# A change to a kernel

A Trainium2 kernel in raw Bass. Each change is traced through the code before it is run; then its result is given, and at the end why.

## The inputs

From the reference program:

~~~python
kernel_name = 'mk_conv_seq_d1_conv_nchw256_3f3193'
_drawn_inputs = setup_inputs
def setup_inputs(seed: int = 0):
    np.random.seed(seed)
    _w = jnp.asarray
    def _rec_inputs():
        import jax
        import jax.numpy as jnp
        _gk = jax.random.key(seed)
        x = -0.0002023 + 1 * jax.random.normal(jax.random.fold_in(_gk, 1), (32, 256, 28, 28), jnp.float32)
        return x
    x = _rec_inputs()
    def _L0_conv_setup():
        import jax, jax.numpy as jnp
        import numpy as np
        KH = KW = 9
        PAD = KH // 2
        NUM_LEVELS = 2
        ANG_LEVELS = 6
        FACBASE = 2
        NBINS = NUM_LEVELS * ANG_LEVELS
        BH, BW = (4, 3)
        EPS = 1e-05
        DN = ('NCHW', 'OIHW', 'NCHW')
        def _logpolar_masks():
            masks = np.zeros((NBINS, 1, KH, KW), np.float32)
            cy, cx = (KH // 2, KW // 2)
            two_pi = 2.0 * np.pi
            for i in range(KH):
                for j in range(KW):
                    dy, dx = (i - cy, j - cx)
                    r = np.hypot(dy, dx)
                    if r < 1.0:
                        continue
                    lev = int(np.floor(np.log(r) / np.log(FACBASE)))
                    lev = min(max(lev, 0), NUM_LEVELS - 1)
                    th = np.arctan2(dy, dx) % two_pi
                    ang = min(int(th / (two_pi / ANG_LEVELS)), ANG_LEVELS - 1)
                    masks[lev * ANG_LEVELS + ang, 0, i, j] = 1.0
            cnt = masks.sum(axis=(1, 2, 3), keepdims=True)
            return masks / np.maximum(cnt, 1.0)
        _MASKS = _logpolar_masks()
        def log_pooling(x):
            B, C, H, W = x.shape
            k = jnp.asarray(_MASKS, dtype=x.dtype)
            y = jax.lax.conv_general_dilated(x.reshape(B * C, 1, H, W), k, (1, 1), [(PAD, PAD), (PAD, PAD)], dimension_numbers=DN)
            y = y.reshape(B, C, BH, BW, H, W)
            y = y.transpose(0, 1, 4, 2, 5, 3)
            return y.reshape(B, C, BH * H, BW * W)
        key = jax.random.key(seed)
        ks = jax.random.split(key, 4)
        B, C, H, W = (32, 256, 28, 28)
        return {'x': jax.random.normal(ks[0], (B, C, H, W), jnp.float32), 'w_conv1': jax.random.normal(ks[1], (C, C, BH, BW), jnp.float32) * 0.02, 'w_center': jax.random.normal(ks[2], (C, C, 1, 1), jnp.float32) * 0.05, 'b_center': jax.random.normal(ks[3], (C,), jnp.float32) * 0.01, 'gamma': jnp.ones((C,), jnp.float32), 'beta': jnp.zeros((C,), jnp.float32)}
    _L0_conv_all = _L0_conv_setup()
    _L0_conv_in = {k: v for k, v in _L0_conv_all.items() if k in ('w_conv1', 'w_center', 'b_center', 'gamma', 'beta', )}
    del _L0_conv_all
    return {
        "x": x,
        "L0_conv_w_conv1": _L0_conv_in["w_conv1"],
        "L0_conv_w_center": _L0_conv_in["w_center"],
        "L0_conv_b_center": _L0_conv_in["b_center"],
        "L0_conv_gamma": _L0_conv_in["gamma"],
        "L0_conv_beta": _L0_conv_in["beta"],
    }
def setup_inputs(seed=0):
    import zlib
    import numpy as np
    out = dict(_drawn_inputs(seed))
    spreads = {'L0_conv_gamma': (1.0, 0.2), 'L0_conv_beta': (0.0, 0.1)}
    factors = {}
    for name, (base, spread) in spreads.items():
        noise = np.random.default_rng([zlib.crc32(name.encode()), seed]).standard_normal(out[name].shape)
        drawn = base * np.exp(spread * noise) if base else spread * noise
        out[name] = jnp.asarray(drawn.astype(out[name].dtype))
    for name, factor in factors.items():
        out[name] = (out[name] * factor).astype(out[name].dtype)
    return out
~~~

## The kernel

This version passes the check below.

~~~python
from contextlib import ExitStack
import concourse.bass as bass
import numpy as np
from concourse import mybir
def conv_bn_relu_program(nc, x, x_wide, w_raw, w_side, b_center, gamma, beta, out, y_dram):
    F32 = mybir.dt.float32
    F32R = mybir.dt.float32r
    ALU = mybir.AluOpType
    ACT = mybir.ActivationFunctionType
    AXIS_X = mybir.AxisListType.X
    IMAGES, P, CH, W, H = x.shape
    EDGE, RIM = 2, 4
    TALL_PITCH = H + 2 * RIM
    CHANNELS = P * CH
    HW = H * W
    U = W // 2
    HALF = U * H
    EPS = 1e-5
    SHORTER = HALF - U
    TALL = H + 2
    RAW_A, RAW_C, RAW_D, RAW_F, RAW_MID, RAW_OUTER = 0, 1, 2, 3, 4, 7
    RAW = 13
    TAP_M1, TAP_M2, TAP_C, TAP_D, TAP_F, TAP_A, TAP_OUTER = 0, 3, 6, 7, 8, 9, 10
    TAPS = 16
    INNER_TAPS = TAP_OUTER
    GROUPS = [(TAP_M1, TAP_C, None, 0.25), (TAP_C, TAP_D, RAW_C, 1.0), (TAP_D, TAP_F, RAW_D, 0.5),
              (TAP_F, TAP_A, RAW_F, -1.0), (TAP_A, TAP_OUTER, RAW_A, -0.5),
              (TAP_OUTER, TAP_OUTER + 2, RAW_OUTER, 1.0 / 14),
              (TAP_OUTER + 2, TAPS, RAW_OUTER + 2, 1.0 / 11)]
    M_GROUP, INNER_GROUPS, FIRST_OUTER_GROUP = 1, 5, 6
    PAIRS = 3
    PAIR_PLACES = [[(1, 0), (0, 0)], [(1, 0), (0, 0)], [(0, 2), (0, 0)]]
    PAIR_SHAPE = [(U - 1, H), (U - 1, H), (U, H - 2)]
    HALF_PLANE = (U - 1) * H
    assert HALF_PLANE == U * (H - 2)
    PAIR = 4 * HALF_PLANE
    ROW3_H, ROW3V_H = H + 4, H + 5
    EDGES = 4
    ROW3_AT, ROW3V_AT = 3, 2
    ROW2_H = ENDS_H = TALL_PITCH
    X_PAD = (W + 2) * H
    BANK = 512
    MBANK = 2 * CH
    ctx = ExitStack()
    with ctx:
        def sb(name, size, dt=F32):
            return ctx.enter_context(nc.sbuf_tensor(name, [P, size], dt))
        def sem(name):
            return ctx.enter_context(nc.semaphore(name))
        def view(buf, first, *dims):
            whole = buf[:, :]
            return bass.AP(whole.tensor, whole.offset + first, [list(whole.ap[0]), *map(list, dims)])
        start_of, end_of, used = {}, {}, [0]
        with ExitStack() as phase1:
            def reused(name, size, dt=F32):
                size = -(-size // 8) * 8
                start_of[name] = used[0]
                used[0] += size
                end_of[name] = used[0]
                return phase1.enter_context(nc.sbuf_tensor(name, [P, size], dt))
            w_stage = reused("w_stage", CH * RAW * CHANNELS)
            spare = reused("spare", 10 * CH * HW - CH * RAW * CHANNELS)
            w_first = reused("w_first", 2 * INNER_TAPS * CHANNELS, F32R)
            w_first_outer = reused("w_first_outer", 2 * (TAPS - INNER_TAPS) * CHANNELS, F32R)
            d03 = reused("d03", ROW3_H * (W + 3) + EDGES)
            row2 = reused("row2", (W + 3) * ROW2_H)
            ends = reused("ends", W * ENDS_H)
            INNER = 6 * HALF
            inner_split = reused("inner_split", 2 * INNER, F32R)
            w_inner = reused("w_inner", 2 * INNER_TAPS * CHANNELS, F32R)
            pooled_split = reused("pooled_split", PAIRS * 2 * PAIR, F32R)
            w_outer = reused("w_outer", 2 * (TAPS - INNER_TAPS) * CHANNELS, F32R)
        PLACE = CH * HW
        PART = 16 * PLACE
        assert PART <= start_of["inner_split"]
        phase2 = sb("phase2", PART)
        phase2_rest = sb("phase2_rest", used[0] - PART)
        def reused_view(first, *dims):
            if first < PART:
                return view(phase2, first, *dims)
            return view(phase2_rest, first - PART, *dims)
        x_pad = sb("x_pad", CH * X_PAD + 2 * H)
        y_stage = sb("y_stage", CH * HW)
        unread = sb("unread", HW)
        D1, D2, VD, SD = 0, HALF, 2 * HALF, 4 * HALF
        INNER_LOW = start_of["inner_split"] + INNER
        POOLED_LOW = start_of["pooled_split"] + PAIR
        def row3(first, *dims):
            return view(d03, ROW3_AT + first, *dims)
        def row3v(first, *dims):
            return reused_view(start_of["pooled_split"] + ROW3V_AT + first, *dims)
        def d_edges():
            return view(d03, 0, (TALL, 2 * U), (TALL - 1, 2))
        def row3v_edges():
            return row3v(-ROW3V_AT, (ROW3V_H, W + 3), (1, EDGES))
        def w_part(c, lo, tap):
            if tap < INNER_TAPS:
                return (w_first, w_inner)[c], (lo * INNER_TAPS + tap) * CHANNELS
            return (w_first_outer, w_outer)[c], (lo * (TAPS - INNER_TAPS) + tap - INNER_TAPS) * CHANNELS
        def w_sums(c, first, n):
            return view((y_stage, spare)[c], first * CHANNELS, (1, n * CHANNELS))
        LAST = IMAGES - 1
        PLACES = used[0] // PLACE
        SLOTS = 1 + PLACES // 2
        assert IMAGES % SLOTS == 0
        ROUNDS = IMAGES // SLOTS
        def places_within(name):
            return end_of[name] // PLACE
        AFTER_STAGE = places_within("spare")
        AFTER_FIRST_INNER = places_within("w_first")
        AFTER_FIRST = places_within("w_first_outer")
        AFTER_SUMS = places_within("ends")
        AFTER_INNER = places_within("w_inner")
        AFTER_PAIR = (start_of["pooled_split"] + 2 * 2 * PAIR) // PLACE
        ALL_PLACES = 2 * (SLOTS - 1)
        def tail_image(round_, d):
            turn = SLOTS * round_ + d
            return {0: LAST, 1: LAST - 1, LAST: 0}.get(turn, turn - 1)
        def y_place(image, first, *dims):
            if isinstance(image, int) and image == LAST - 1:
                return view(phase2, first, *dims)
            return view(y_stage, first, *dims)
        def y_slot(d):
            return y_stage[:, :] if d == 0 else reused_view(2 * (d - 1) * PLACE, (1, PLACE))
        def x_slot(d, o):
            if d == 0:
                return view(x_pad, o * X_PAD + 2 * H, (1, HW))
            return reused_view((2 * d - 1) * PLACE + o * HW, (1, HW))
        def x_slot_whole(d):
            if d == 0:
                return view(x_pad, 2 * H, (X_PAD, CH), (1, HW))
            return reused_view((2 * d - 1) * PLACE, (HW, CH), (1, HW))
        minus_pivot = sb("minus_pivot", CH)
        sums = sb("sums", 2 * CH * IMAGES)
        totals = sb("totals", 2 * CH)
        square = sb("square", CH)
        mean = sb("mean", CH)
        bias = sb("bias", CH)
        gam = sb("gam", CH)
        bet = sb("bet", CH)
        var = sb("var", CH)
        std = sb("std", CH)
        rstd = sb("rstd", CH)
        newton = sb("newton", CH)
        bn_scale = sb("bn_scale", CH)
        bn_shift = sb("bn_shift", CH)
        acc = ctx.enter_context(nc.psum_tensor("acc", [P, 8 * BANK], F32))
        params_loaded = sem("params_loaded")
        w_loaded = [[sem(f"w_loaded{c}{part}") for part in range(2)] for c in range(CH)]
        w_plus_ready = sem("w_plus_ready")
        w_sums_ready = sem("w_sums_ready")
        w_moved = sem("w_moved")
        w_hi_ready = sem("w_hi_ready")
        w_lo_ready = sem("w_lo_ready")
        zeroed = sem("zeroed")
        warmed_up = sem("warmed_up")
        x_loaded = [sem(f"x_loaded{c}") for c in range(CH)]
        d_ready = sem("d_ready")
        v_ready = sem("v_ready")
        inner_hi_ready = sem("inner_hi_ready")
        inner_lo_ready = sem("inner_lo_ready")
        row2_begun = sem("row2_begun")
        row2_ready = sem("row2_ready")
        ends_begun = sem("ends_begun")
        sum_turns = sem("sum_turns")
        row3_ready = sem("row3_ready")
        row3v_ready = sem("row3v_ready")
        box4_ready = sem("box4_ready")
        box3_ready = sem("box3_ready")
        ends_ready = sem("ends_ready")
        pooled_ready = sem("pooled_ready")
        pooled_hi_ready = sem("pooled_hi_ready")
        pooled_lo_ready = sem("pooled_lo_ready")
        m_done = sem("m_done")
        inner_done = sem("inner_done")
        pooled_done = sem("pooled_done")
        m_copied = sem("m_copied")
        middle_summed = sem("middle_summed")
        middle_taken = sem("middle_taken")
        y_ready = sem("y_ready")
        y_saved = sem("y_saved")
        pivot_ready = sem("pivot_ready")
        y_measured = sem("y_measured")
        bn_chain = sem("bn_chain")
        var_ready = sem("var_ready")
        std_ready = sem("std_ready")
        bn_ready = sem("bn_ready")
        tail_loaded = [sem(f"tail_loaded{d}") for d in range(SLOTS)]
        tail_x_loaded = [sem(f"tail_x_loaded{d}") for d in range(SLOTS)]
        scaled = sem("scaled")
        relu_done = sem("relu_done")
        stored = [sem(f"stored{d}") for d in range(SLOTS)]
        WARM_UP = 70
        KINDS = 2
        MOMENTS = KINDS * CH
        FREE = 1
        def wait_from_one(engine, semaphore, count):
            if isinstance(count, int) and count <= 0:
                return
            engine.wait_ge(semaphore, count)
        block = ctx.enter_context(nc.Block())
        ZEROED = 9
        @block.gpsimd
        def _(pool):
            n = 0
            for edge in (std[:, :], pooled_split[:, 2 * PAIR:2 * PAIR + HALF], row2[:, :], ends[:, :],
                         x_pad[:, 0:2 * H], x_pad[:, X_PAD:X_PAD + 2 * H], x_pad[:, CH * X_PAD:], d_edges(), row3v_edges()):
                if edge.dtype == F32R:
                    edge = edge.bitcast(F32)
                nc.gpsimd.memset(edge, 0.0).then_inc(zeroed, 1)
                n += 1
            assert n == ZEROED
            def add_from(image, c, buf, first_column, n_columns):
                return pool.dma_start(view(buf, 0, (1, n_columns * TALL_PITCH)),
                                      x_wide[bass.ds(image, 1), :, c, bass.ds(
                                          (first_column + EDGE) * TALL_PITCH, n_columns * TALL_PITCH)]
                                      .rearrange("n p f -> p (n f)"), accum_op=ALU.add)
            def wait_first(semaphore, count):
                pool.wait_ge(semaphore, count)
                nc.gpsimd.sem_inc(sum_turns, 1)
            def image_sums(image):
                for c in range(CH):
                    s = CH * image + c
                    wait_first(row2_begun, s + 1)
                    add_from(image, c, row2, -1, W + 3).then_inc(row2_ready, 16)
                    wait_first(ends_begun, s + 1)
                    add_from(image, c, ends, 2, W).then_inc(ends_ready, 16)
                    if isinstance(image, int) and c == 0:
                        sum_weights()
            def sum_weights():
                parts = [w_side[:, k, :] for k in range(3)]
                parts += 2 * [w_raw[:, 1, RAW_MID:RAW_MID + 3, :].rearrange("p k o -> p (k o)")]
                pool.dma_start(w_sums(1, 0, 3), parts[0]).then_inc(w_plus_ready, 16)
                for k in range(1, len(parts)):
                    wait_first(w_plus_ready, 16 * k)
                    pool.dma_start(w_sums(1, 0, 3), parts[k], accum_op=ALU.add).then_inc(w_plus_ready, 16)
            image_sums(0)
            with pool.Fori(1, IMAGES) as image:
                image_sums(image)
            for round_ in range(1, ROUNDS):
                for d in range(SLOTS):
                    pool.wait_ge(stored[d], 16 * round_)
                    pool.dma_start(x_slot_whole(d), x[tail_image(round_, d)].rearrange("p c w h -> p c (w h)"))\
                        .then_inc(tail_x_loaded[d], 16)
        @block.sync
        def _(sp):
            def load_x(image, c):
                sp.dma_start(view(x_pad, c * X_PAD + 2 * H, (1, HW)),
                             x[bass.ds(image, 1), :, c].rearrange("n p w h -> p (n w h)"))\
                    .then_inc(x_loaded[c], 16)
            def load_weights(c, part):
                first, end = ((0, RAW_OUTER), (RAW_OUTER, RAW))[part]
                sp.dma_start(view(w_stage, (c * RAW + first) * CHANNELS, (1, (end - first) * CHANNELS)),
                             w_raw[:, c, first:end, :].rearrange("p k o -> p (k o)"))\
                    .then_inc(w_loaded[c][part], 16)
            def image_steps(image, first=False, last=False):
                for c in range(CH):
                    if not last:
                        sp.wait_ge(row3_ready, CH * image + c + 1)
                        sp.wait_ge(v_ready, CH * image + c + 1)
                        sp.wait_ge(ends_begun, CH * image + c + 1)
                        load_x(image + 1, c)
                    if c == 0 and not first and not last:
                        sp.wait_ge(y_ready, CH * image + FREE)
                        sp.dma_start(y_dram[bass.ds(image - 1, 1)].rearrange("n p f -> p (n f)"),
                                     y_stage[:, :]).then_inc(y_saved, 16)
            def load_tail_y(round_, d):
                sp.dma_start(y_slot(d), y_dram[tail_image(round_, d)]).then_inc(tail_loaded[d], 16)
            def load_tail_x(round_, d):
                sp.dma_start(x_slot_whole(d), x[tail_image(round_, d)].rearrange("p c w h -> p c (w h)"))\
                    .then_inc(tail_loaded[d], 16)
            def load_places(first, end):
                for k in range(max(first, 1), min(end, ALL_PLACES)):
                    (load_tail_x if k % 2 else load_tail_y)(0, 1 + k // 2)
            load_x(0, 0)
            load_weights(0, 0)
            sp.wait_ge(row2_ready, 16)
            load_weights(0, 1)
            load_x(0, 1)
            load_weights(1, 0)
            load_weights(1, 1)
            for dst, src in ((bias, b_center), (gam, gamma), (bet, beta)):
                sp.dma_start(dst[:, :], src).then_inc(params_loaded, 16)
            image_steps(0, first=True)
            with sp.Fori(1, LAST - 2) as image:
                image_steps(image)
            image_steps(LAST - 2)
            sp.wait_ge(w_lo_ready, CH * len(GROUPS))
            sp.wait_ge(y_saved, 16 * (LAST - 3))
            load_places(1, 2)
            image_steps(LAST - 1)
            load_places(2, 9)
            image_steps(LAST, last=True)
            sp.wait_ge(y_saved, 16 * (LAST - 1))
            load_places(9, AFTER_STAGE)
            sp.wait_ge(inner_done, CH * IMAGES - 1)
            load_places(AFTER_STAGE, AFTER_FIRST_INNER)
            sp.wait_ge(pooled_done, PAIRS * (CH * IMAGES - 1))
            load_places(AFTER_FIRST_INNER, AFTER_FIRST)
            sp.wait_ge(inner_lo_ready, 2 * CH * IMAGES)
            sp.wait_ge(pooled_ready, PAIRS * CH * IMAGES)
            load_places(AFTER_FIRST, AFTER_SUMS)
            sp.wait_ge(inner_done, CH * IMAGES)
            load_places(AFTER_SUMS, AFTER_INNER)
            sp.wait_ge(pooled_done, PAIRS * CH * IMAGES - 1)
            load_places(AFTER_INNER, AFTER_PAIR)
            sp.wait_ge(pooled_done, PAIRS * CH * IMAGES)
            load_places(AFTER_PAIR, ALL_PLACES)
            for round_ in range(1, ROUNDS):
                for d in range(SLOTS):
                    sp.wait_ge(stored[d], 16 * round_)
                    load_tail_y(round_, d)
            for d in range(SLOTS):
                sp.wait_ge(stored[d], 16 * ROUNDS)
        @block.scalar
        def _(act):
            def split_weights(c, groups):
                for g in groups:
                    a, b, raw, factor = GROUPS[g]
                    if raw is None:
                        act.wait_ge(w_sums_ready, c + 1)
                        source = w_sums(c, 0, b - a)
                    else:
                        act.wait_ge(w_loaded[c][raw >= RAW_OUTER], 16)
                        source = view(w_stage, (c * RAW + raw) * CHANNELS, (1, (b - a) * CHANNELS))
                    dst, at = w_part(c, 0, a)
                    nc.scalar.activation(view(dst, at, (1, (b - a) * CHANNELS)), source, ACT.Copy,
                                         scale=factor).then_inc(w_hi_ready, 1)
            def split_inner(s):
                act.wait_ge(v_ready, s + 1)
                nc.scalar.activation(view(inner_split, 0, (1, SD)), reused_view(INNER_LOW, (1, SD)), ACT.Copy)\
                    .then_inc(inner_hi_ready, 1)
                nc.scalar.activation(view(inner_split, SD, (HALF, 2), (H, U), (1, H)),
                                     view(d03, 2, (U * TALL - 2, 2), (TALL, U), (1, H)), ACT.Copy)\
                    .then_inc(inner_hi_ready, 1)
            def begin_sum(image, c, buf, n_columns, begun):
                act.wait_ge(x_loaded[c], 16 * (image + 1))
                nc.scalar.activation(view(buf, RIM, (TALL_PITCH, n_columns), (1, H)),
                                     view(x_pad, c * X_PAD, (H, n_columns), (1, H)), ACT.Copy).then_inc(begun, 1)
            def begin_row2(image, c):
                begin_sum(image, c, row2, W + 3, row2_begun)
            def begin_ends(image, c):
                begin_sum(image, c, ends, W, ends_begun)
            def split_pooled(s, j):
                act.wait_ge(pooled_ready, PAIRS * s + j + 1)
                nc.scalar.activation(view(pooled_split, 2 * j * PAIR, (1, PAIR)),
                                     reused_view(POOLED_LOW + 2 * j * PAIR, (1, PAIR)), ACT.Copy)\
                    .then_inc(pooled_hi_ready, 1)
            def copy_middle(image):
                act.wait_ge(m_done, image + 1)
                wait_from_one(act, y_measured, MOMENTS * image)
                if isinstance(image, int) and image == LAST:
                    act.wait_ge(y_saved, 16 * (LAST - 1))
                else:
                    wait_from_one(act, y_saved, 16 * image)
                if isinstance(image, int) and image == 0:
                    act.wait_ge(w_lo_ready, CH * len(GROUPS))
                for m in range(2):
                    nc.scalar.activation(y_place(image, m * H, (HW, CH), (2 * H, U), (1, H)),
                                         view(acc, (MBANK + CH * m) * BANK, (BANK, CH), (1, U), (U, H)), ACT.Copy)\
                        .then_inc(m_copied, 1)
            def make_pivot():
                for o in range(CH):
                    act.wait_ge(y_ready, o + 1 + FREE)
                    wait_from_one(act, pivot_ready, o)
                    nc.scalar.activation(unread[:, :], view(y_stage, o * HW, (1, HW)), ACT.Identity,
                                         scale=-1.0 / HW, accum_out=minus_pivot[:, o:o + 1])\
                        .then_inc(pivot_ready, 1)
            def measure(image, o):
                act.wait_ge(y_ready, CH * image + o + 1 + FREE)
                act.wait_ge(pivot_ready, CH)
                for kind, function in enumerate((ACT.Identity, ACT.Square)):
                    wait_from_one(act, y_measured, MOMENTS * image + KINDS * o + kind)
                    nc.scalar.activation(unread[:, :], y_place(image, o * HW, (1, HW)), function,
                                         bias=minus_pivot[:, o:o + 1],
                                         accum_out=sums[:, bass.ds((kind * CH + o) * IMAGES + image, 1)])\
                        .then_inc(y_measured, 1)
            def image_steps(image, first=False, second=False, last=False):
                for c in range(CH):
                    s = CH * image + c
                    if c == 0 and not first:
                        copy_middle(image - 1)
                    split_inner(s)
                    if c == 1 and not first:
                        measure(image - 1, 1)
                    if first:
                        split_weights(c, range(len(GROUPS)))
                        act.wait_ge(warmed_up, 1)
                    following = (image, 1) if c == 0 else (image + 1, 0)
                    ended = last and c == CH - 1
                    split_pooled(s, 0)
                    act.wait_ge(pooled_ready, PAIRS * s + 2)
                    if not ended:
                        begin_row2(*following)
                    split_pooled(s, 1)
                    split_pooled(s, 2)
                    if not ended:
                        begin_ends(*following)
                    if second and c == 0:
                        make_pivot()
                    if c == 0 and not first:
                        measure(image - 1, 0)
            act.sem_inc(m_copied, FREE)
            act.wait_ge(zeroed, 1)
            nc.scalar.activation(std[:, :], std[:, :], ACT.Sqrt)
            act.wait_ge(zeroed, ZEROED)
            begin_row2(0, 0)
            begin_ends(0, 0)
            image_steps(0, first=True)
            image_steps(1, second=True)
            with act.Fori(2, LAST) as image:
                image_steps(image)
            image_steps(LAST, last=True)
            copy_middle(LAST)
            for o in range(CH):
                measure(LAST, o)
            act.wait_ge(var_ready, 1)
            nc.scalar.activation(std[:, :], var[:, :], ACT.Sqrt).then_inc(std_ready, 1)
            act.wait_ge(bn_ready, 1)
            for round_ in range(ROUNDS):
                for d in range(SLOTS):
                    turn = round_ * SLOTS + d
                    for o in range(CH):
                        act.wait_ge(scaled, CH * turn + o + 1)
                        nc.scalar.activation(x_slot(d, o), x_slot(d, o), ACT.Relu,
                                             bias=bn_shift[:, o:o + 1]).then_inc(relu_done, 1)
                    act.wait_ge(relu_done, CH * (turn + 1))
                    act.dma_start(out[tail_image(round_, d)].rearrange("p c w h -> p c (w h)"),
                                  x_slot_whole(d)).then_inc(stored[d], 16)
        @block.vector
        def _(dve):
            add = lambda out_, a, b: nc.vector.tensor_tensor(out_, a, b, ALU.add)
            sub = lambda out_, a, b: nc.vector.tensor_tensor(out_, a, b, ALU.subtract)
            chain = [0]
            def link(ins):
                chain[0] += 1
                ins.then_inc(bn_chain, 1)
                dve.wait_ge(bn_chain, chain[0])
            def transform_weights(c):
                def raw(k, n=1):
                    return view(w_stage, (c * RAW + k) * CHANNELS, (1, n * CHANNELS))
                def side(k, n=1):
                    return view(y_stage, (3 + k) * CHANNELS, (1, n * CHANNELS))
                dve.wait_ge(w_loaded[c][0], 16)
                if c == 1:
                    dve.wait_ge(w_plus_ready, 5 * 16)
                    nc.vector.scalar_tensor_tensor(out=w_sums(1, 3, 3), in0=raw(RAW_MID, 3), scalar=-4.0,
                                                   in1=w_sums(1, 0, 3), op0=ALU.mult, op1=ALU.add)\
                        .then_inc(w_sums_ready, 1)
                    return
                nc.vector.scalar_tensor_tensor(out=side(0), in0=raw(RAW_F), scalar=2.0, in1=raw(RAW_D),
                                               op0=ALU.mult, op1=ALU.add)
                add(side(1), raw(RAW_A), raw(RAW_D))
                nc.vector.scalar_tensor_tensor(out=side(2), in0=raw(RAW_C), scalar=2.0, in1=raw(RAW_A),
                                               op0=ALU.mult, op1=ALU.add).then_inc(w_moved, 1)
                dve.wait_ge(w_moved, 1)
                nc.vector.scalar_tensor_tensor(out=view(y_stage, 0, (1, 3 * CHANNELS)), in0=raw(RAW_MID, 3),
                                               scalar=2.0, in1=side(0, 3), op0=ALU.mult, op1=ALU.add)\
                    .then_inc(w_moved, 1)
                dve.wait_ge(w_moved, 2)
                nc.vector.scalar_tensor_tensor(out=side(0, 3), in0=raw(RAW_MID, 3), scalar=-2.0,
                                               in1=side(0, 3), op0=ALU.mult, op1=ALU.add)\
                    .then_inc(w_sums_ready, 1)
            def lo_of_weights(c, groups):
                for g in groups:
                    a, b, raw, factor = GROUPS[g]
                    dve.wait_ge(w_hi_ready, c * len(GROUPS) + g + 1)
                    if raw is None:
                        source = w_sums(c, 0, b - a)
                    else:
                        source = view(w_stage, (c * RAW + raw) * CHANNELS, (1, (b - a) * CHANNELS))
                    hi, hi_at = w_part(c, 0, a)
                    lo, lo_at = w_part(c, 1, a)
                    nc.vector.scalar_tensor_tensor(
                        out=view(lo, lo_at, (1, (b - a) * CHANNELS)), in0=source, scalar=factor,
                        in1=view(hi, hi_at, (1, (b - a) * CHANNELS)).bitcast(F32),
                        op0=ALU.mult, op1=ALU.subtract).then_inc(w_lo_ready, 1)
            every_other_column = (2 * H, U), (1, H)
            def take_middle(image):
                dve.wait_ge(m_copied, 2 * image + 2 + FREE)
                even, odd = (y_place(image, q * H, (HW, CH), *every_other_column) for q in range(2))
                add(even, even, odd).then_inc(middle_summed, 1)
                dve.wait_ge(middle_summed, image + 1)
                nc.vector.scalar_tensor_tensor(out=odd, in0=odd, scalar=-2.0, in1=even,
                                               op0=ALU.mult, op1=ALU.add).then_inc(middle_taken, 1)
            def take_y(image):
                dve.wait_ge(pooled_done, PAIRS * CH * (image + 1))
                dve.wait_ge(middle_taken, image + 1 + FREE)
                for o in range(CH):
                    y = y_place(image, o * HW, (H, 2), (2 * H, U), (1, H))
                    add(y, view(acc, 2 * o * BANK, (BANK, 2), (H, U), (1, H)), y).then_inc(y_ready, 1)
            def pooled_place(s, j, first, *dims):
                wait_from_one(dve, pooled_done, PAIRS * s - PAIRS + j + 1)
                return reused_view(POOLED_LOW + 2 * j * PAIR + first, *dims)
            def pooled_sums(s, j, box, box_at, box_between, box_h, other, other_at, other_between, other_h):
                u, h = PAIR_SHAPE[j]
                add(pooled_place(s, j, 0, (PAIR // 2, 2), (h, 2 * u), (1, h)),
                    box(box_at, (box_between, 2), (box_h, 2 * u), (1, h)),
                    view(other, other_at, (other_between, 2), (other_h, 2 * u), (1, h))).then_inc(pooled_ready, 1)
            def short_sum(s, m):
                u, h = PAIR_SHAPE[2]
                return add(pooled_place(s, 2, m * PAIR // 2, (HALF_PLANE, 2), (h, u), (1, h)),
                           row3(ROW3_H + 1 + 4 * m, (ROW3_H, 2), (2 * ROW3_H, u), (1, h)),
                           view(ends, RIM - 2 + 6 * m, (ENDS_H, 2), (2 * ENDS_H, u), (1, h)))
            def lo_of_pooled(s, j):
                dve.wait_ge(pooled_hi_ready, PAIRS * s + j + 1)
                sub(view(pooled_split, (2 * j + 1) * PAIR, (1, PAIR)),
                    reused_view(POOLED_LOW + 2 * j * PAIR, (1, PAIR)),
                    view(pooled_split, 2 * j * PAIR, (1, PAIR)).bitcast(F32))\
                    .then_inc(pooled_lo_ready, 1)
            def columns(c, first_column, step, n, *more):
                return view(x_pad, c * X_PAD + (first_column + 2) * H, *more, (step * H, n), (1, H))
            def differences(image, c):
                s = CH * image + c
                dve.wait_ge(x_loaded[c], 16 * (image + 1))
                wait_from_one(dve, pooled_ready, PAIRS * s)
                if not (isinstance(image, int) and s == 0):
                    nc.vector.memset(d_edges(), 0.0)
                sub(view(d03, 1, (U * TALL, 2), (TALL, U), (1, H)),
                    columns(c, -1, 2, U, (H, 2)), columns(c, 1, 2, U, (H, 2))).then_inc(d_ready, 1)
                even, odd = (view(x_pad, c * X_PAD + (q + 2) * H, *every_other_column) for q in range(2))
                wait_from_one(dve, inner_done, s)
                add(reused_view(INNER_LOW + D1, (1, U), (U, H)), even, odd)
                sub(reused_view(INNER_LOW + D2, (1, U), (U, H)), odd, even)
                dve.wait_ge(d_ready, s + 1)
                add(reused_view(INNER_LOW + VD, (HALF, 2), (H, U), (1, H)),
                    view(d03, 0, (U * TALL + 1, 2), (TALL, U), (1, H)),
                    view(d03, 1, (U * TALL + 1, 2), (TALL, U), (1, H))).then_inc(v_ready, 1)
            def lo_of_sums(s):
                dve.wait_ge(inner_hi_ready, 2 * s + 1)
                sub(view(inner_split, INNER, (1, SD)), reused_view(INNER_LOW, (1, SD)),
                    view(inner_split, 0, (1, SD)).bitcast(F32)).then_inc(inner_lo_ready, 1)
            def lo_of_shifted(s):
                dve.wait_ge(inner_hi_ready, 2 * s + 2)
                sub(view(inner_split, INNER + SD, (HALF, 2), (H, U), (1, H)),
                    view(d03, 2, (U * TALL - 2, 2), (TALL, U), (1, H)),
                    view(inner_split, SD, (HALF, 2), (H, U), (1, H)).bitcast(F32)).then_inc(inner_lo_ready, 1)
            def three_columns(image, c):
                s = CH * image + c
                dve.wait_ge(x_loaded[c], 16 * (image + 1))
                dve.wait_ge(row2_ready, 16 * (s + 1))
                wait_from_one(dve, pooled_done, PAIRS * s - PAIRS + 1)
                if not (isinstance(image, int) and s == 0):
                    nc.vector.memset(row3v_edges(), 0.0)
                dve.wait_ge(inner_lo_ready, 2 * s + 2)
                nc.vector.memset(row3(-ROW3_AT, (ROW3_H, W + 3), (1, EDGES)), 0.0)
                add(row3(1, (ROW3_H, W + 2), (1, H)), view(row2, 4, (ROW2_H, W + 2), (1, H)),
                    columns(c, 0, 1, W + 2)).then_inc(row3_ready, 1)
                dve.wait_ge(row3_ready, s + 1)
                add(row3v(2, (ROW3V_H, W + 2), (1, H + 1)), row3(0, (ROW3_H, W + 2), (1, H + 1)),
                    row3(1, (ROW3_H, W + 2), (1, H + 1))).then_inc(row3v_ready, 1)
            def boxes(s):
                dve.wait_ge(row3v_ready, s + 1)
                three = row3(1, (ROW3_H, W + 2), (1, H + 2))
                add(three, row3v(1, (ROW3V_H, W + 2), (1, H + 2)), three).then_inc(box3_ready, 1)
                dve.wait_ge(box3_ready, s + 1)
                four = row3v(0, (ROW3V_H, W + 2), (1, H + 3))
                add(four, four, row3v(2, (ROW3V_H, W + 2), (1, H + 3))).then_inc(box4_ready, 1)
            def first_sum(s):
                dve.wait_ge(box4_ready, s + 1)
                pooled_sums(s, 0, row3v, 0, 4 * ROW3V_H + 3, ROW3V_H, row2, 0, 5 * ROW2_H + 8, ROW2_H)
            def second_sum(s):
                dve.wait_ge(box3_ready, s + 1)
                pooled_sums(s, 1, row3, 4, 4 * ROW3_H - 4, ROW3_H, row2, 8, 5 * ROW2_H - 8, ROW2_H)
            def third_sum(s):
                dve.wait_ge(ends_ready, 16 * (s + 1))
                short_sum(s, 0)
                short_sum(s, 1).then_inc(pooled_ready, 1)
            def first_image():
                for c in range(CH):
                    differences(0, c)
                    transform_weights(c)
                    lo_of_sums(c)
                    lo_of_weights(c, range(INNER_GROUPS))
                    lo_of_shifted(c)
                    three_columns(0, c)
                    boxes(c)
                    first_sum(c)
                    second_sum(c)
                    lo_of_weights(c, [FIRST_OUTER_GROUP - 1])
                    lo_of_pooled(c, 0)
                    third_sum(c)
                    lo_of_weights(c, range(FIRST_OUTER_GROUP, len(GROUPS)))
                    lo_of_pooled(c, 1)
                    lo_of_pooled(c, 2)
            def image_steps(image, second=False):
                for c in range(CH):
                    s = CH * image + c
                    differences(image, c)
                    if c == 0:
                        take_middle(image - 1)
                    else:
                        lo_of_pooled(s - 1, PAIRS - 1)
                    lo_of_sums(s)
                    lo_of_shifted(s)
                    three_columns(image, c)
                    if second and c == 0:
                        take_y(image - 1)
                    boxes(s)
                    if not second and c == 0:
                        take_y(image - 1)
                    first_sum(s)
                    second_sum(s)
                    lo_of_pooled(s, 0)
                    third_sum(s)
                    lo_of_pooled(s, 1)
                    if c == CH - 1:
                        lo_of_pooled(s, PAIRS - 1)
            dve.sem_inc(y_ready, FREE)
            dve.sem_inc(middle_taken, FREE)
            dve.wait_ge(zeroed, ZEROED)
            first_image()
            image_steps(1, second=True)
            with dve.Fori(2, LAST) as image:
                image_steps(image)
            image_steps(LAST)
            take_middle(LAST)
            take_y(LAST)
            dve.wait_ge(y_measured, MOMENTS * IMAGES)
            link(nc.vector.reduce_sum(totals[:, :], view(sums, 0, (IMAGES, 2 * CH), (1, IMAGES)), AXIS_X))
            link(nc.vector.tensor_scalar(totals[:, :], totals[:, :], 1.0 / (IMAGES * HW), None, ALU.mult))
            link(nc.vector.tensor_tensor(square[:, :], totals[:, 0:CH], totals[:, 0:CH], ALU.mult))
            link(sub(var[:, :], totals[:, CH:2 * CH], square[:, :]))
            nc.vector.tensor_scalar(var[:, :], var[:, :], 0.0, EPS, ALU.max, ALU.add).then_inc(var_ready, 1)
            dve.wait_ge(params_loaded, 48)
            dve.wait_ge(pivot_ready, CH)
            link(sub(mean[:, :], totals[:, 0:CH], minus_pivot[:, :]))
            link(add(mean[:, :], mean[:, :], bias[:, :]))
            link(sub(bn_shift[:, :], bias[:, :], mean[:, :]))
            dve.wait_ge(std_ready, 1)
            link(nc.vector.reciprocal(rstd[:, :], std[:, :]))
            link(nc.vector.tensor_tensor(newton[:, :], rstd[:, :], rstd[:, :], ALU.mult))
            link(nc.vector.tensor_tensor(newton[:, :], newton[:, :], var[:, :], ALU.mult))
            link(nc.vector.tensor_scalar(newton[:, :], newton[:, :], -0.5, 1.5, ALU.mult, ALU.add))
            link(nc.vector.tensor_tensor(rstd[:, :], rstd[:, :], newton[:, :], ALU.mult))
            link(nc.vector.tensor_tensor(bn_scale[:, :], rstd[:, :], gam[:, :], ALU.mult))
            link(nc.vector.tensor_tensor(bn_shift[:, :], bn_shift[:, :], bn_scale[:, :], ALU.mult))
            add(bn_shift[:, :], bn_shift[:, :], bet[:, :]).then_inc(bn_ready, 1)
            for round_ in range(ROUNDS):
                for d in range(SLOTS):
                    wait_from_one(dve, tail_loaded[d], 16 * round_ + 32 * (d > 0) - 16 * (d == 1))
                    wait_from_one(dve, tail_x_loaded[d], 16 * round_)
                    for o in range(CH):
                        nc.vector.scalar_tensor_tensor(
                            out=x_slot(d, o), in0=y_slot(d)[:, o * HW:(o + 1) * HW],
                            scalar=bn_scale[:, o:o + 1], in1=x_slot(d, o), op0=ALU.mult, op1=ALU.add)\
                            .then_inc(scaled, 1)
        @block.tensor
        def _(pe):
            def products(c, o, tap, place, buf, hi, lo, *dims, start=False, stop=False):
                hi_w, hi_at = w_part(c, 0, tap)
                lo_w, lo_at = w_part(c, 1, tap)
                hi_w, lo_w = (view(w, at + o * P, (1, P)) for w, at in ((hi_w, hi_at), (lo_w, lo_at)))
                hi_in, lo_in = view(buf, hi, *dims), view(buf, lo, *dims)
                nc.tensor.matmul(place, hi_w, hi_in, start=start, stop=False)
                nc.tensor.matmul(place, lo_w, hi_in, start=False, stop=False)
                return nc.tensor.matmul(place, hi_w, lo_in, start=False, stop=stop)
            pe.wait_ge(zeroed, 2)
            zeros = pooled_split[:, 2 * PAIR:2 * PAIR + HALF]
            for k in range(WARM_UP):
                warm = nc.tensor.matmul(view(acc, 7 * BANK, (1, HALF)), zeros[:, 0:P], zeros,
                                        start=True, stop=True)
            warm.then_inc(warmed_up, 1)
            with pe.Fori(0, IMAGES) as image:
                for c in range(CH):
                    s = CH * image + c
                    pe.wait_ge(w_lo_ready, c * len(GROUPS) + M_GROUP)
                    pe.wait_ge(inner_lo_ready, 2 * s + 1)
                    if c == 0:
                        pe.wait_ge(m_copied, 2 * image + FREE)
                    for m, (tap, data) in enumerate(((TAP_M1, D1), (TAP_M2, D2))):
                        for o in range(CH):
                            bank = (MBANK + CH * m + o) * BANK
                            products(c, o, tap + 1, view(acc, bank, (1, HALF)),
                                     inner_split, data, INNER + data, (1, HALF), start=c == 0)
                            products(c, o, tap, view(acc, bank + U, (1, SHORTER)),
                                     inner_split, data, INNER + data, (1, SHORTER))
                            last = products(c, o, tap + 2, view(acc, bank, (1, SHORTER)),
                                            inner_split, data + U, INNER + data + U, (1, SHORTER), stop=c == CH - 1)
                    if c == CH - 1:
                        last.then_inc(m_done, 1)
                    pe.wait_ge(w_lo_ready, c * len(GROUPS) + INNER_GROUPS)
                    pe.wait_ge(inner_lo_ready, 2 * s + 2)
                    for o in range(CH):
                        if c == 0:
                            pe.wait_ge(y_ready, CH * image + FREE)
                        for q, (with_v, with_d) in enumerate(((TAP_D, TAP_C), (TAP_A, TAP_F))):
                            place = view(acc, (2 * o + q) * BANK, (1, HALF))
                            at = VD + q * HALF
                            products(c, o, with_v, place, inner_split, at, INNER + at, (1, HALF), start=c == 0)
                            at = SD + q * HALF
                            last = products(c, o, with_d, place, inner_split, at, INNER + at, (1, HALF))
                    last.then_inc(inner_done, 1)
                    for j in range(PAIRS):
                        pe.wait_ge(w_lo_ready, c * len(GROUPS) + min(FIRST_OUTER_GROUP + j, len(GROUPS)))
                        pe.wait_ge(pooled_lo_ready, PAIRS * s + j + 1)
                        u, h = PAIR_SHAPE[j]
                        for m, (u0, h0) in enumerate(PAIR_PLACES[j]):
                            for o in range(CH):
                                for q in range(2):
                                    place = view(acc, (2 * o + q) * BANK + u0 * H + h0, (H, u), (1, h))
                                    between, step = (HALF_PLANE, h) if j == 2 else (h, 2 * h)
                                    at = 2 * j * PAIR + m * PAIR // 2 + q * between
                                    last = products(c, o, TAP_OUTER + 2 * j + m, place, pooled_split, at, at + PAIR,
                                                    (step, u), (1, h), stop=c == CH - 1 and j == PAIRS - 1 and m == 1)
                        last.then_inc(pooled_done, 1)
def kernel(x, L0_conv_w_conv1, L0_conv_w_center, L0_conv_b_center, L0_conv_gamma, L0_conv_beta):
    import numpy as np
    import concourse.bacc as bacc
    from concourse import mybir
    from concourse.bass_utils import run_bass_kernel_spmd
    images, channels, height, width = x.shape
    halves = channels // 128
    w = np.asarray(L0_conv_w_conv1).reshape(channels, channels, -1).transpose(1, 2, 0)
    center = np.asarray(L0_conv_w_center).reshape(channels, channels).T[:, None, :]
    w = np.concatenate([w, center], axis=1)
    order = [0, 2, 3, 5, 4, w.shape[1] - 1, 1, 9, 6, 8, 11, 10, 7]
    by_half = np.arange(channels).reshape(128, halves).T.reshape(-1)
    w_raw = np.ascontiguousarray(w[:, order][:, :, by_half].reshape(128, halves, len(order), channels))
    a, c, d, f = (w_raw[:, 1, k] for k in range(4))
    w_side = np.stack([np.concatenate(part, axis=1) for part in ((d, d, a), (f, a, c), (f, np.zeros_like(a), c))], axis=1)
    def per_partition(v):
        return np.ascontiguousarray(np.asarray(v).reshape(128, -1))
    x_cols = np.ascontiguousarray(
        np.asarray(x).reshape(images, 128, halves, height, width).transpose(0, 1, 2, 4, 3))
    x_wide = np.pad(x_cols, ((0, 0), (0, 0), (0, 0), (2, 2), (4, 4))).reshape(images, 128, halves, -1)
    arrays = {
        "x": x_cols,
        "x_wide": x_wide,
        "w_raw": w_raw,
        "w_side": np.ascontiguousarray(w_side),
        "b_center": per_partition(L0_conv_b_center),
        "gamma": per_partition(L0_conv_gamma),
        "beta": per_partition(L0_conv_beta),
    }
    nc = bacc.Bacc("TRN2", target_bir_lowering=False, num_devices=1)
    f32 = mybir.dt.float32
    args = [nc.dram_tensor(name, a.shape, f32, kind="ExternalInput").ap() for name, a in arrays.items()]
    out = nc.dram_tensor("out", (images, 128, halves, width, height), f32, kind="ExternalOutput").ap()
    y_dram = nc.dram_tensor("y_dram", (images, 128, halves * height * width), f32, kind="Internal").ap()
    conv_bn_relu_program(nc, *args, out, y_dram)
    result = run_bass_kernel_spmd(nc, [arrays], core_ids=[0])
    got = np.asarray(result.results[0]["out"]).reshape(images, 128, halves, width, height)
    return np.ascontiguousarray(got.transpose(0, 1, 2, 4, 3)).reshape(images, channels, height, width)
~~~

## The check

Each version is built for the chip and then run in the instruction-level simulator with its race detector on. The run must end, and the outputs must be finite and agree with the reference within bounds. A version can fail by a data race, a semaphore race, a deadlock, NaN or inf, wrong values, a read of memory that it has not written, or a refusal by the build. The simulator fills memory that was never written with NaN and refuses most reads of bytes that still belong to an earlier tile.

## Change 1, to the kernel above

~~~diff
--- before.py
+++ after.py
@@ -99,6 +99,13 @@
             return (w_first_outer, w_outer)[c], (lo * (TAPS - INNER_TAPS) + tap - INNER_TAPS) * CHANNELS
         def w_sums(c, first, n):
             return view((y_stage, spare)[c], first * CHANNELS, (1, n * CHANNELS))
+        ALL_LO = len(GROUPS) + INNER_GROUPS
+        def outer_weights(g):
+            a, b = (t - INNER_TAPS for t in GROUPS[g][:2])
+            n = (1, (b - a) * CHANNELS)
+            return (view(w_outer, a * CHANNELS, n),
+                    view(w_outer, (TAPS - INNER_TAPS + a) * CHANNELS, n),
+                    view(spare, (6 + a) * CHANNELS, n))
         LAST = IMAGES - 1
         PLACES = used[0] // PLACE
         SLOTS = 1 + PLACES // 2
@@ -152,6 +159,9 @@
         w_moved = sem("w_moved")
         w_hi_ready = sem("w_hi_ready")
         w_lo_ready = sem("w_lo_ready")
+        w_outer_hi_ready = sem("w_outer_hi_ready")
+        w_outer_begun = sem("w_outer_begun")
+        w_outer_lo_ready = [sem(f"w_outer_lo_ready{k}") for k in range(2)]
         zeroed = sem("zeroed")
         warmed_up = sem("warmed_up")
         x_loaded = [sem(f"x_loaded{c}") for c in range(CH)]
@@ -225,8 +235,8 @@
                     add_from(image, c, row2, -1, W + 3).then_inc(row2_ready, 16)
                     wait_first(ends_begun, s + 1)
                     add_from(image, c, ends, 2, W).then_inc(ends_ready, 16)
-                    if isinstance(image, int) and c == 0:
-                        sum_weights()
+                    if isinstance(image, int):
+                        (sum_weights, low_outer_weights)[c]()
             def sum_weights():
                 parts = [w_side[:, k, :] for k in range(3)]
                 parts += 2 * [w_raw[:, 1, RAW_MID:RAW_MID + 3, :].rearrange("p k o -> p (k o)")]
@@ -234,6 +244,11 @@
                 for k in range(1, len(parts)):
                     wait_first(w_plus_ready, 16 * k)
                     pool.dma_start(w_sums(1, 0, 3), parts[k], accum_op=ALU.add).then_inc(w_plus_ready, 16)
+            def low_outer_weights():
+                for g in range(INNER_GROUPS, len(GROUPS)):
+                    high, low, whole = outer_weights(g)
+                    wait_first(w_outer_begun, g - INNER_GROUPS + 1)
+                    pool.dma_start(low.bitcast(F32), whole, accum_op=ALU.add).then_inc(w_outer_lo_ready[g - INNER_GROUPS], 16)
             image_sums(0)
             with pool.Fori(1, IMAGES) as image:
                 image_sums(image)
@@ -285,7 +300,9 @@
             with sp.Fori(1, LAST - 2) as image:
                 image_steps(image)
             image_steps(LAST - 2)
-            sp.wait_ge(w_lo_ready, CH * len(GROUPS))
+            sp.wait_ge(w_lo_ready, ALL_LO)
+            for k in range(2):
+                sp.wait_ge(w_outer_lo_ready[k], 16)
             sp.wait_ge(y_saved, 16 * (LAST - 3))
             load_places(1, 2)
             image_steps(LAST - 1)
@@ -326,6 +343,15 @@
                     dst, at = w_part(c, 0, a)
                     nc.scalar.activation(view(dst, at, (1, (b - a) * CHANNELS)), source, ACT.Copy,
                                          scale=factor).then_inc(w_hi_ready, 1)
+            def begin_outer_weights(g):
+                a, b, raw, factor = GROUPS[g]
+                high, low, whole = outer_weights(g)
+                source = view(w_stage, (RAW + raw) * CHANNELS, (1, (b - a) * CHANNELS))
+                act.wait_ge(w_loaded[1][1], 16)
+                nc.scalar.activation(high, source, ACT.Copy, scale=factor).then_inc(w_outer_hi_ready, 1)
+                nc.scalar.activation(whole, source, ACT.Copy, scale=factor)
+                act.wait_ge(w_outer_hi_ready, g - INNER_GROUPS + 1)
+                nc.scalar.activation(low, high.bitcast(F32), ACT.Copy, scale=-1.0).then_inc(w_outer_begun, 1)
             def split_inner(s):
                 act.wait_ge(v_ready, s + 1)
                 nc.scalar.activation(view(inner_split, 0, (1, SD)), reused_view(INNER_LOW, (1, SD)), ACT.Copy)\
@@ -354,7 +380,7 @@
                 else:
                     wait_from_one(act, y_saved, 16 * image)
                 if isinstance(image, int) and image == 0:
-                    act.wait_ge(w_lo_ready, CH * len(GROUPS))
+                    act.wait_ge(w_lo_ready, ALL_LO)
                 for m in range(2):
                     nc.scalar.activation(y_place(image, m * H, (HW, CH), (2 * H, U), (1, H)),
                                          view(acc, (MBANK + CH * m) * BANK, (BANK, CH), (1, U), (U, H)), ACT.Copy)\
@@ -380,12 +406,16 @@
                     s = CH * image + c
                     if c == 0 and not first:
                         copy_middle(image - 1)
+                    if first and c == 1:
+                        begin_outer_weights(INNER_GROUPS)
                     split_inner(s)
                     if c == 1 and not first:
                         measure(image - 1, 1)
                     if first:
-                        split_weights(c, range(len(GROUPS)))
+                        split_weights(c, range(len(GROUPS) if c == 0 else INNER_GROUPS))
                         act.wait_ge(warmed_up, 1)
+                    if first and c == 1:
+                        begin_outer_weights(INNER_GROUPS + 1)
                     following = (image, 1) if c == 0 else (image + 1, 0)
                     ended = last and c == CH - 1
                     split_pooled(s, 0)
@@ -577,10 +607,12 @@
                     boxes(c)
                     first_sum(c)
                     second_sum(c)
-                    lo_of_weights(c, [FIRST_OUTER_GROUP - 1])
+                    if c == 0:
+                        lo_of_weights(c, [FIRST_OUTER_GROUP - 1])
                     lo_of_pooled(c, 0)
                     third_sum(c)
-                    lo_of_weights(c, range(FIRST_OUTER_GROUP, len(GROUPS)))
+                    if c == 0:
+                        lo_of_weights(c, range(FIRST_OUTER_GROUP, len(GROUPS)))
                     lo_of_pooled(c, 1)
                     lo_of_pooled(c, 2)
             def image_steps(image, second=False):
@@ -692,7 +724,10 @@
                             last = products(c, o, with_d, place, inner_split, at, INNER + at, (1, HALF))
                     last.then_inc(inner_done, 1)
                     for j in range(PAIRS):
-                        pe.wait_ge(w_lo_ready, c * len(GROUPS) + min(FIRST_OUTER_GROUP + j, len(GROUPS)))
+                        if c == 0:
+                            pe.wait_ge(w_lo_ready, min(FIRST_OUTER_GROUP + j, len(GROUPS)))
+                        elif j < 2:
+                            pe.wait_ge(w_outer_lo_ready[j], 16)
                         pe.wait_ge(pooled_lo_ready, PAIRS * s + j + 1)
                         u, h = PAIR_SHAPE[j]
                         for m, (u0, h0) in enumerate(PAIR_PLACES[j]):
~~~

### Trace

1. The hunks, in order.
- `ALL_LO`, `outer_weights(g)`: views `high` and `low` in `w_outer` (F32R), `whole` in `spare` (F32).
- New semaphores `w_outer_hi_ready`, `w_outer_begun`, `w_outer_lo_ready[0..1]`.
- Pool `image_sums(0)`: at c = 1 calls `low_outer_weights`.
- `low_outer_weights`: accumulating DMA `whole` into `low.bitcast(F32)`, one per group 5 and 6.
- SP: before `load_places(1, 2)` waits `w_lo_ready >= ALL_LO` and both `w_outer_lo_ready`.
- ACT `begin_outer_weights(g)`: three copies writing `high`, `whole`, `low`.
- `copy_middle(0)` waits `ALL_LO`.
- ACT first image, c = 1: `begin_outer_weights(5)` before `split_inner`, `begin_outer_weights(6)` after `split_weights`, which now covers groups 0–4.
- DVE: outer `lo_of_weights` only at c = 0.
- PE: at c = 1 waits `w_outer_lo_ready[j]` for j < 2.

2. Counts. `len(GROUPS)` = 7, so `ALL_LO` = 12. DVE increments `w_lo_ready` 7 times at c = 0 and 5 times at c = 1: 12. PE at c = 1 waits 7 + 1 = 8 and 7 + 5 = 12, both reached. `w_hi_ready` gets 7 + 5 = 12; the last DVE wait is 1·7 + 4 + 1 = 12. PE at c = 0 waits 6, 7, 7 as before. Each `w_outer_lo_ready[k]` is raised by one DMA only, so 16 means that DMA has landed.

3. Addresses, with CHANNELS = 256, INNER_TAPS = 10, TAPS = 16.
- g = 5: a = 0, b = 2; `high` = `w_outer` 0..512, `low` 1536..2048, `whole` = `spare` 1536..2048.
- g = 6: a = 2, b = 6; `high` 512..1536, `low` 2048..3072, `whole` = `spare` 2048..3072.
`w_outer` holds 2·6·256 = 3072. These offsets equal `w_part(1, 0, a)` and `w_part(1, 1, a)`. `spare` holds 15680 − 6656 = 9024, and `w_sums(1, ...)` uses 0..1536, so `whole` is in bounds and disjoint from it. Source offsets are (13+7)·256 = 5120 and (13+9)·256 = 5632, ending at 6656, which is exactly the end of `w_stage`.

4. Does PE read finished weights? Pair j reads taps 10+2j and 11+2j. Pair 0 needs group 5; pairs 1 and 2 need group 6. The wait at j = 1 stands earlier in PE's stream than j = 2. The chain for `low` is ACT write, `w_outer_begun`, pool wait, DMA, `w_outer_lo_ready`. For `high`, ACT itself waits on `w_outer_hi_ready` before writing `low`, so `high` precedes the same chain. The value is −high + whole, the quantity DVE computed before.

5. Deadlock? `begin_outer_weights(5)` waits `w_loaded[1][1]`, which SP issues after `row2_ready >= 16`; that depends on `begin_row2(0, 0)`, issued at the start. Pool reaches `low_outer_weights` after `ends_begun >= 2`, raised by ACT at the end of its c = 0 step. ACT's group 6 call comes after `split_inner(1)` (needs `v_ready >= 2`) and `split_weights(1)` (needs `w_sums_ready >= 2`, raised by DVE's `transform_weights(1)` after it waits for `sum_weights`, which pool issued at c = 0). None of these waits on pool's later work. Pool then continues to image 1, whose `row2_begun >= 3` ACT raises later. No cycle forms.

6. Later overwrites of `spare` and `w_stage`. PLACE = 1568. `spare` 1536..3072 is flat 8192..9728, places 5 and 6. SP loads them in `load_places(2, 9)`, after the new waits on both `w_outer_lo_ready`, so the DMA's reads are finished. ACT's reads of `w_stage` at 5120..6656 (places 3, 4) are also overwritten there; the `high` read is covered by step 4, and the `whole` read rests on the same ordering as step 8. `y_place(LAST - 1)` uses place 0, flat 0..1568, untouched by the new code.

7. Legality. The Trainium skill, "DMA: Bandwidth & Descriptors", allows accumulation only from GpSimd, and this DMA is issued by `pool`. Both sides are F32 through the bitcast, so no cast arises. ACT writes `low` as F32R from an SBUF source, an element-aligned 4-byte operand. Is `−high` altered by that rounding? `high` is already rounded, so its negation is representable. The DMA then leaves an unrounded F32 sum in bytes that the matmul reads as F32R. Whether the build objects to such a producer, the Trainium skill does not say; this stays open. Numerically the low part is a small correction, so any truncation is minor.

8. Who orders the write of `whole` before the DMA that reads it? The ACT sequence is:
- `activation(high, source, ...).then_inc(w_outer_hi_ready, 1)`
- `activation(whole, source, ...)` with no increment
- `act.wait_ge(w_outer_hi_ready, ...)`
- `activation(low, high.bitcast(F32), ...).then_inc(w_outer_begun, 1)`
The wait names only the first instruction. Pool's `wait_first(w_outer_begun, ...)` names the last, which was issued after the `whole` write on the same engine. The Trainium skill, "PSUM — Partial Sum Buffer", states that ScalarE's queue is strict FIFO and that an increment attached to an engine instruction fires on its completion. It gives explicit in-order completion only for matmuls. The `low` copy runs through the same single pipeline behind the `whole` copy, has the same length (512 or 1024 elements), and does not read `whole`. The hazard of reading fresh data on the same engine is limited to `high` → `low`, which the `w_outer_hi_ready` wait closes. The cross-engine read is therefore released by completion of a later instruction of a FIFO engine. This is the thinnest link, resting on FIFO order plus `w_outer_begun`.

9. Names. `whole` is written under `spare` and read under `spare`. `low` is written under `w_outer` before the accumulate reads it, so no unwritten byte enters the sum. ACT's first `w_outer` write has no earlier accessor, since PE's first read follows step 4. The two DMAs target disjoint ranges, 1536..2048 and 2048..3072, so the accumulates cannot lose each other's writes. While DMA 5 runs, ACT writes only group 6 ranges, `inner_split` and `w_inner`.

10. Semaphore races. `w_outer_hi_ready`: increment, wait 1, then increment, wait 2, all on ACT; the second increment is issued after the first wait. `w_outer_begun`: two increments from ACT, waits 1 then 2 on pool; the increments come from one FIFO stream, group 5 first. The removed DVE calls took with them waits on `w_hi_ready` 13 and 14. They ordered the removed subtractions and, through their `w_lo_ready` increments, PE's c = 1 reads of `high`, which `w_outer_lo_ready` now orders; `copy_middle(0)` protects `y_stage`, whose last weight reader is `lo_of_weights(0, 0)`, inside the 12.

11. Weighing. Counts, addresses and values agree, and no wait is unreachable. No fault is certain. Two risks remain: the DMA's read of `whole`, closed by `wait_first(w_outer_begun, g - INNER_GROUPS + 1)` on a later ACT instruction, and a build objection to a DMA producing F32R matmul weights, which the printed lines do not decide. The forecast is a pass, with refusal and a race as the alternatives.

Verdict before the run: it passes the check (chance of passing: 66 in 100).

### Result

The version passed the check. It also gave the right result on a Trainium2 chip.

## Why change 1 passed

A near version read memory that it had not written, or went out of bounds:

~~~text
RuntimeError: Attempt to read data for sbuf tensor w_outer (id: 16) accessed memory that's potentially conflicting with
  - phase2_rest (line 47, 
~~~

From that version to this one:

~~~diff
--- before.py
+++ after.py
@@ -105,5 +105,5 @@
             n = (1, (b - a) * CHANNELS)
             return (view(w_outer, a * CHANNELS, n),
-                    reused_view(start_of["w_outer"] + (TAPS - INNER_TAPS + a) * CHANNELS, n),
+                    view(w_outer, (TAPS - INNER_TAPS + a) * CHANNELS, n),
                     view(spare, (6 + a) * CHANNELS, n))
         LAST = IMAGES - 1
@@ -249,5 +249,5 @@
                     high, low, whole = outer_weights(g)
                     wait_first(w_outer_begun, g - INNER_GROUPS + 1)
-                    pool.dma_start(low, whole, accum_op=ALU.add).then_inc(w_outer_lo_ready[g - INNER_GROUPS], 16)
+                    pool.dma_start(low.bitcast(F32), whole, accum_op=ALU.add).then_inc(w_outer_lo_ready[g - INNER_GROUPS], 16)
             image_sums(0)
             with pool.Fori(1, IMAGES) as image:
~~~

The fragile place is the name under which the low halves of groups 5 and 6 are written. PE reads them through `w_part(c, 1, tap)`, which at c = 1 returns `w_outer` from offset 6·256 = 1536 to 3072. The line `view(w_outer, (TAPS - INNER_TAPS + a) * CHANNELS, n)` makes both writers use that tensor: ACT's negated copy and the accumulating DMA. `low.bitcast(F32)` changes only the dtype.

The near version wrote the same bytes through `reused_view(start_of["w_outer"] + ...)`. That offset lies above `PART`, so it resolves to `phase2_rest`, the tensor the message names against `w_outer`. The refused read is likely PE's matmul with `lo_w`; the message does not name it. The rule comes from the message: bytes last written under `phase2_rest` may not be read as `w_outer`. The addresses are identical, so it is a check on names; no chip result for the near version is shown.

The passing kernel also writes through `reused_view(INNER_LOW, ...)` and `POOLED_LOW`. There `lo_of_sums` and `lo_of_pooled` rewrite those bytes under `inner_split` and `pooled_split` before PE reads them.

For order, `pe.wait_ge(w_outer_lo_ready[j], 16)` and SP's two waits before `load_places` each follow a single DMA per semaphore.

The trace in hindsight. Steps 3 and 9 decided it: `low` matches `w_part(1, 1, a)` and is written under `w_outer`.

Step 9 has one false claim: "ACT writes only group 6 ranges, `inner_split` and `w_inner`". ACT never waits on `w_outer_lo_ready[0]`, so it may also write `pooled_split`, `row2`, `ends` and, in `copy_middle(0)`, `y_stage` during that DMA; these are disjoint from its ranges.

Step 7's doubt is settled: the build accepted the DMA into float32r weights.

Step 8 rested on a guess: the Trainium skill, "PSUM — Partial Sum Buffer", states strict FIFO for ScalarE's queue, not completion order. The race detector accepted the read of `whole` and the chip result was right, which does not establish that order in general.

To carry over. When a change moves the writer of a buffer that shares its bytes with another tensor, check that the last write before each read goes through the tensor name the reader uses; for a DMA between SBUF tensors, as here, take a dtype change by `bitcast` of that tensor, not through the alias.
